# A change to a kernel

A Trainium2 kernel in raw Bass. Each change is traced through the code before it is run; then its result is given, and at the end why.

## The inputs

From the reference program:

~~~python
kernel_name = 'mk_perceiver_d1_seqx_r2_258c3a'
~~~

The reference program's inputs, by name, type and shape:

~~~text
x: float32 [16, 64, 512]
ctx_1024: float32 [16, 1601, 512]
mask_BxSxS2_ik1: int32 [16, 64, 1601]
L0_xattn_gamma: float32 [512]
L0_xattn_beta: float32 [512]
L0_attn_W_qkv: float32 [1536, 512]
L0_attn_W_out: float32 [512, 512]
L0_ffn_router_w: float32 [8, 512]
L0_ffn_expert_w1: float32 [8, 2048, 512]
L0_ffn_expert_w2: float32 [8, 512, 2048]
~~~

## The kernel

This version passes the check below. Parts that the changes do not touch are left out, as marked.

~~~python
from contextlib import ExitStack
import concourse.bass as bass
from concourse import mybir
ALU = mybir.AluOpType
ACT = mybir.ActivationFunctionType
AX = mybir.AxisListType
F32 = mybir.dt.float32
F32R = mybir.dt.float32r
I32 = mybir.dt.int32
P = 128
BATCH, SEQ, D = 16, 64, 512
T = 1601
TILES = BATCH * SEQ // P
KC = D // P
BLK = 512
CHUNKS = -(-T // P)
T_REST = T - (CHUNKS - 1) * P
NBLK = -(-T // BLK)
# ... lines 19 to 22 left out
TOP_K = 2
TOKENS = TILES * P
SLOTS = (TOP_K * TOKENS + EXPERTS * (P - 1)) // P
ROOM = TOKENS // P + 1
PLACES = EXPERTS * ROOM
ROW = 16
WIDTHS = (288, 320, 288, 272, 256, 248, 240, 240)
# ... lines 30 to 35 left out
UP_BANKS = 3
TURN = 7
# ... lines 38 to 44 left out
C_ID, C_TRI, C_ONE, C_ME, C_SPARE, C_EXP = 0, P, 2 * P, 3 * P, 3 * P + 1, 3 * P + 2
# ... lines 46 to 51 left out
RESTS = 3
LAST = TILES - 1
def fill_order():
# ... lines 55 to 57 left out
    for kind in ("xq", "rest0", "rest1", "qr"):
# ... lines 59 to 62 left out
    for kind in ("xq", "rest0", "rest1"):
        yield kind, 1, 0
    for r in range(1, TILES):
        for n in range(NBLK):
            yield "p", r - 1, n
        for kind, t in (("logit", r - 3), ("xn", r - 2), ("qr", r), ("rank", r - 3), ("g", r - 2), ("s", r - 2),
                        ("u", r - 2), ("pt", r - 2), ("out", r - 2), ("xq", r + 1), ("rest0", r + 1),
                        ("rest1", r + 1), ("xr", r - 2)):
            if 0 <= t < TILES:
                yield kind, t, 0
# ... lines 73 to 81 stand in the diff
def by_act(kind, t, n):
    if kind == "xn":
        return t != LAST
    return n % 2 == 0 if kind in ("wq", "wk", "m") else kind not in ("out", "qr", "logit", "rank", "pt")
ACTS = [by_act(kind, t, n) for kind, t, n in FILLS]
def filled_at(kind, t, n=0):
    return FILL[kind, t, n] + 1
def copied_at(kind, t, n=0):
    i = FILL[kind, t, n]
    return ACTS[i], ACTS[:i + 1].count(ACTS[i])
def bank_at(kind, t, n=0):
    return NBLK + FILL[kind, t, n] % BANKS
def bank_before(kind, t, n=0):
# ... lines 95 to 102 left out
        self.engine, self.semaphore, self.before, self.n = engine, semaphore, 0, 0
    def then_next(self, instruction):
        instruction.then_inc(self.semaphore, 1)
        self.n += 1
        self.engine.wait_ge(self.semaphore, self.before + self.n)
    def enter(self, turn, per_turn):
        self.start = self.before + self.n
        self.before, self.n, self.per_turn = turn * per_turn + self.start, 0, per_turn
    def leave(self, turns):
        assert self.n == self.per_turn, self.n
        self.before, self.n = self.start + turns * self.per_turn, 0
def tiles_in(width):
    return [(a, min(P, width - a)) for a in range(0, width, P)]
PER_CHUNK = [FC] * len(KINDS)
# ... lines 117 to 122 stand in the diff
class Window:
    def __init__(self, kind, turn=None):
        self.kind, self.turn, self.width = kind, turn, KINDS[kind]
        self.tiles = tiles_in(self.width)
        self.turned = self.width > 2 * P
        self.par, self.ring = kind % 2, kind % 4
    def at(self, per_window, k=0):
        base = sum(per_window[:self.kind]) + k
        return base if self.turn is None else self.turn * per_window[self.kind] + base
STATIC = [Window(kind) for kind in range(EXPERTS)]
# ... lines 133 to 138 left out
def yb_of(w, t):
    return (w.at(PER_TILE, t)) % 2 if w.turn is None else 0
def adds_before(w, half):
    if w.turn is None:
# ... lines 143 to 150 stand in the diff
    same = [v for v in STATIC[:w.kind] if not v.turned and (w.turned or v.par == w.par)]
    return same[-1].at(PER_TILE, len(same[-1].tiles)) if same else 0
def build(nc, x, ctx_in, ctx_turned, mask, gamma, beta, w_qkv, w_out, w_router, w1, w2, consts, acc):
    tokens_x = nc.dram_tensor("tokens_x", (TOKENS + P, D), F32, kind="Internal").ap()
    slots_m = nc.dram_tensor("slots_m", (PLACES * P, ROW), F32, kind="Internal").ap()
    with ExitStack() as stack:
        def sb(name, shape, dt=F32):
            return stack.enter_context(nc.sbuf_tensor(name, shape, dt))
        def sem(name):
            return stack.enter_context(nc.semaphore(name))
# ... lines 161 to 164 left out
        zeros = sb("zeros", [P, D])
        row_no = sb("row_no", [P, PLACES], I32)[:]
        with nc.sbuf_tensor("arena", [P, 45704], F32) as arena:
            pass
        with (nc.sbuf_tensor("before_raw", [P, 13312], F32), nc.sbuf_tensor("w_raw_a", [P, 6, WBLK], F32) as w_raw_a,
              nc.sbuf_tensor("w_raw_b", [P, 2, WBLK], F32) as w_raw_b):
            pass
        high_c = sb("high_c", [P, 2, WBLK], F32R)
        h_ring = sb("h_ring", [P, RING, 2, WIDEST], F32R)
# ... lines 174 to 195 left out
        ident = cst[:, C_ID:C_ID + P]
        before_me = cst[:, C_TRI:C_TRI + P]
        ones = cst[:, C_ONE:C_ONE + P]
# ... lines 199 to 206 left out
        xn = arena[:, 4096:4608]
# ... lines 208 to 210 left out
        xr = [arena[:, 6144 + i * D:6144 + (i + 1) * D] for i in range(2)]
        xrT = view(7168, KC, P)
# ... lines 213 to 227 left out
        xq = arena[:, 40064:40064 + D]
        att = arena[:, 40576:40576 + D]
        gam = arena[:, 41088:41088 + D]
# ... lines 231 to 236 stand in the diff
        w_raw = [w_raw_a[:, j, :] for j in range(6)] + [w_raw_b[:, j, :] for j in range(2)]
        w_low = [low_a[:, j, :] for j in range(6)] + [low_b[:, j, :] for j in range(2)]
# ... lines 239 to 246 left out
        at = [0]
        def rt(*dims):
            n = dims[0] * (dims[1] if len(dims) == 2 else 1)
            a = route[:, at[0]:at[0] + n]
            at[0] += n
            return a.rearrange("p (a b) -> p a b", a=dims[0]) if len(dims) == 2 else a
        logit, logit2, tmp, rank = rt(EXPERTS), rt(EXPERTS), rt(EXPERTS), rt(EXPERTS)
# ... lines 254 to 256 left out
        both = [rt(EXPERTS) for _ in range(2)]
        cum = [rt(EXPERTS) for _ in range(TILES + 1)]
# ... lines 259 to 263 left out
        ahead = [rt(3, ROW) for _ in range(4)]
        room_row, capacity = rt(EXPERTS), rt(EXPERTS)
        count, key, place = rt(EXPERTS), rt(EXPERTS), rt(EXPERTS)
        pairs, pairs2 = rt(EXPERTS, EXPERTS), rt(EXPERTS, EXPERTS)
        order_f, count_p, over, lots, base = (rt(EXPERTS) for _ in range(5))
        step_order, step_base, ends = rt(EXPERTS), rt(EXPERTS), rt(EXPERTS + 1)
        over_i, lots_i = rt(EXPERTS).bitcast(I32), rt(EXPERTS).bitcast(I32)
        order_i, row_i = rt(EXPERTS).bitcast(I32), rt(EXPERTS).bitcast(I32)
# ... lines 272 to 277 stand in the diff
        def bank(i, n=1):
            return ps[:, i * BLK:(i + n) * BLK]
        x_in, x1_in, x_rest_in, cst_in, gb_in = sem("x_in"), sem("x1_in"), sem("x_rest_in"), sem("cst_in"), sem("gb_in")
        wq_in, wk_in, wv_in, wo_in, rw_in = sem("wq_in"), sem("wk_in"), sem("wv_in"), sem("wo_in"), sem("rw_in")
        ctx_here = [sem(f"ctx_here{b}") for b in range(NBLK - 1)]
        ctx_last_here = [sem(f"ctx_last_here{b}") for b in range(NBLK - 1)]
        ctxT_here = [sem(f"ctxT_here{b}") for b in range(NBLK - 1)]
# ... lines 285 to 288 left out
        filled = sem("filled")
# ... lines 290 to 292 left out
        masked = sem("masked")
        negtop_ready = sem("negtop_ready")
        exp_done = sem("exp_done")
        pv_block = sem("pv_block")
# ... lines 297 to 303 stand in the diff
        top_ready = sem("top_ready")
        xn2_ready = sem("xn2_ready")
# ... lines 306 to 308 left out
        sent, acc_set = sem("sent"), sem("acc_set")
        count_done = sem("count_done")
        places_free = sem("places_free")
        x_out = [sem(f"x_out{i}") for i in range(2)]
# ... lines 313 to 318 stand in the diff
        x_turned, x_high_ready, x_ready = sem("x_turned"), sem("x_high_ready"), sem("x_ready")
        up_done, gelu_done = sem("up_done"), sem("gelu_done")
        h_high_ready, h_ready = sem("h_high_ready"), sem("h_ready")
# ... lines 322 to 332 left out
        def wait_past(eng, semaphore, value):
            if not isinstance(value, int) or value > 0:
                eng.wait_ge(semaphore, value)
        def tile_of(j):
            return res[:, j * D:(j + 1) * D]
        def runs(j):
            return 0 <= j < TILES
        def carry_waits(dve):
            dve.memset(small[:, 20:21], 0.0)
        def carry_pool_waits(pool, own, column=22):
# ... lines 343 to 347 left out
        def wait_copied(eng, kind, t, n=0):
# ... lines 349 to 351 left out
        def _(sp):
# ... lines 353 to 361 left out
            def load_rest(p):
                if p >= RESTS:
                    sp.wait_ge(pv_block, summed_at(p - RESTS, NBLK - 1))
# ... lines 365 to 377 left out
            def store_sum(t):
                act, count = copied_at("out", t)
                sp.wait_ge(copied[act], count)
                sp.dma_start(acc[t * P:(t + 1) * P, :], tile_of(t)).then_inc(acc_set, 16)
            def store_token(t):
                sp.wait_ge(xn2_ready, t + 1)
                sp.dma_start(tokens_x[t * P:(t + 1) * P, :], xr[t % 2]).then_inc(x_out[t % 2], 16)
# ... lines 385 to 393 left out
            sp.wait_ge(filled, filled_at("wk", 0, KC - 1))
            sp.dma_start(raw_v, w_qkv[:, 2 * WBLK:].rearrange("p (k h) -> p k h", k=KC)).then_inc(wv_in, 16)
            sp.dma_start(raw_out, w_out.rearrange("p (k h) -> p k h", k=KC)).then_inc(wo_in, 16)
            load_mask(1)
# ... lines 398 to 405 stand in the diff
                         x[2 * P:, :].rearrange("(t p) d -> p t d", p=P)).then_inc(x_rest_in, 16)
            load_rest(2)
            load_mask(2)
            sp.wait_ge(filled, filled_at("vo", 0, KC - 1))
            load_ctx(0, 1)
            load_ctx(0, 2)
            for r in range(1, TILES):
                if runs(r + 1):
# ... lines 414 to 421 stand in the diff
                        load_rest(r + 2)
                if r == LAST:
                    for blk in range(NBLK - 1):
# ... lines 425 to 439 stand in the diff
            sp.wait_ge(order_ready, 1)
            for w in STATIC[1:]:
                e = sp.value_load(order_i[0:1, w.kind:w.kind + 1], min_val=0, max_val=EXPERTS - 1)
                before = STATIC[w.kind - 1]
# ... lines 444 to 460 left out
        def _(pool):
            own = Steps(pool, p_own)
            def bounds(p):
# ... lines 464 to 467 left out
                pool.tensor_scalar(bound, mask_sb, 0, MASKED - LIMIT, ALU.is_equal, ALU.mult).then_inc(bound_ready, 1)
            def add_bias(j):
                pool.wait_ge(xq_ready, j + 1)
                carry_pool_waits(pool, own)
                pool.tensor_tensor(tile_of(j), tile_of(j), bet, ALU.add).then_inc(biased, 1)
            def places_kept(t):
                pool.wait_ge(sent, t * (16 * TOP_K))
                if t < LAST:
                    pool.tensor_tensor(small[:, 40 + t:41 + t], small[:, 21:22], small[:, 21:22], ALU.add
                                       ).then_inc(places_free, 1)
            def send(t):
                par = t % 2
                if 1 <= t < LAST:
                    places_kept(t)
                pool.wait_ge(gates_ready, t + 1)
                pool.wait_ge(pos_ready, t + 1)
                carry_pool_waits(pool, own)
                for n in range(TOP_K):
                    where = bass.IndirectOffsetOnAxis(ap=pos[par][:, n:n + 1], axis=0)
                    pool.indirect_dma_start(out=slots_m, out_offset=where, in_=meta[par][:, n, :], in_offset=None
                                            ).then_inc(sent, 16)
            pool.iota(row_no, pattern=[[1, PLACES]], base=0, channel_multiplier=PLACES).then_inc(row_counted, 1)
            own.then_next(pool.memset(small[:, 21:22], 0.0))
            for n in range(2):
                pool.memset(small[:, 24 + n:25 + n], 0.0).then_inc(places_free, 1)
            bounds(0)
# ... lines 494 to 522 stand in the diff
                for t, (a, m) in enumerate(w.tiles):
                    pool.wait_ge(y_ready, w.at(PER_TILE, t + 1))
                    carry_pool_waits(pool, own)
                    pool.indirect_dma_start(
                        out=acc, out_offset=bass.IndirectOffsetOnAxis(ap=ahead[w.ring][:, t, :].bitcast(I32)[0:m, 1:2],
                                                                      axis=0),
# ... lines 529 to 535 stand in the diff
                if w.kind == 2:
                    pool.wait_ge(acc_set, 16 * (TILES + 1))
                if w.kind >= 2:
                    add(STATIC[w.kind - 2])
            pool.wait_ge(more_ready, 1)
            more = in_use(pool)
            add(STATIC[-2])
# ... lines 543 to 557 left out
        def _(pe):
            att_ps = bank(NBLK - 1)
            def open_fill(kind, t, n=0):
                if (prev := bank_before(kind, t, n)) is not None:
                    act, count = prev
                    pe.wait_ge(copied[act], count)
                return bank(bank_at(kind, t, n))
            def turn_weights(kind, raw, hc):
                o = open_fill(kind, 0, hc)
                for k in range(KC):
                    mm = pe.transpose(o[:, k * P:(k + 1) * P], raw[:, k, hc * P:(hc + 1) * P], ident)
                mm.then_inc(filled, 1)
            def fold(kind, left, right):
                for m in range(KC):
                    o = open_fill(kind, 0, m)
                    for hc in range(KC):
                        mm = pe.matmul(o, left[:, hc, m * P:(m + 1) * P], right[:, hc, :],
                                       start=(hc == 0), stop=(hc == KC - 1))
                    mm.then_inc(filled, 1)
            def turn_rows(kind, t, rows):
                o = open_fill(kind, t)
                for k in range(KC):
                    mm = pe.transpose(o[:, k * P:(k + 1) * P], rows[:, k * P:(k + 1) * P], ident)
# ... lines 581 to 584 left out
            def turn_rest(p):
                pe.wait_ge(rest_here[p % RESTS], p // RESTS * 32 + 32)
                for b in range(2):
                    o = open_fill(f"rest{b}", p)
                    for k in range(KC):
                        mm = pe.transpose(o[:, k * P:k * P + T_REST], rest[p % RESTS][0:T_REST, b, k * P:(k + 1) * P],
                                          ident[0:T_REST, 0:T_REST])
                    mm.then_inc(filled, 1)
            def scores(p, blk):
# ... lines 594 to 598 left out
                for k in range(KC):
                    for b in range(2):
                        mm = pe.matmul(bank(blk)[64 * b:64 * b + 64, :], xqT[:, k, 64 * b:64 * b + 64],
                                       ctxT[blk][:, b, k, :], start=(k == 0), stop=(k == KC - 1))
                mm.then_inc(scored, 1)
            def rest_scores(p):
                wait_copied(pe, "rest1", p)
                o = open_fill("qr", p)
                for k in range(KC):
                    for b in range(2):
                        mm = pe.matmul(o[64 * b:64 * b + 64, 0:T_REST], xqT[:, k, 64 * b:64 * b + 64],
                                       ctxT_rest[:, b, k, :], start=(k == 0), stop=(k == KC - 1))
                mm.then_inc(filled, 1)
            def turn_prob(j):
                pe.wait_ge(exp_done, j + 1)
                for n, blk in enumerate(PV_ORDER):
                    o = open_fill("p", j, n)
                    for c in range(4 * blk, min(4 * blk + 4, CHUNKS)):
                        m = P if c < CHUNKS - 1 else T_REST
                        rows = prob_by_row[:, blk, c % 4, :] if blk < NBLK - 1 else prob[:, c * P:T]
                        mm = pe.transpose(o[0:m, (c % 4) * P:(c % 4 + 1) * P], rows, ident)
                    mm.then_inc(filled, 1)
            def sums(j, blk):
# ... lines 622 to 632 left out
                for c in chunks:
                    m = P if c < CHUNKS - 1 else T_REST
                    for b in range(2):
                        here = ctxb_last if j == LAST else ctxb
                        rows = here[blk][:, b, c % 4, :] if blk < NBLK - 1 else rest[j % RESTS][0:T_REST, b, :]
                        mm = pe.matmul(att_ps[64 * b:64 * b + 64, :], probT[0:m, c, 64 * b:64 * b + 64], rows,
# ... lines 639 to 644 left out
            def keys(t):
                wait_copied(pe, "xn", t)
                o = open_fill("g", t)
                for hc in range(KC):
                    for k in range(KC):
                        mm = pe.matmul(o[:, hc * P:(hc + 1) * P], scores_w[:, k, hc * P:(hc + 1) * P], xnT[:, k, :],
                                       start=(k == 0), stop=(k == KC - 1))
                mm.then_inc(filled, 1)
            def own_scores(t):
                wait_copied(pe, "g", t)
                o = open_fill("s", t)
                for k in range(KC):
                    for b in range(2):
                        q = slice(64 * b, 64 * b + 64)
                        mm = pe.matmul(o[q, q], gT[:, k, q], xnT[:, k, q], start=(k == 0), stop=(k == KC - 1))
                mm.then_inc(filled, 1)
            def values(t):
                wait_copied(pe, "xn", t)
                o = open_fill("u", t)
                for k in range(KC):
                    mm = pe.matmul(o, xnT[:, k, :], values_w[:, k, :], start=(k == 0), stop=(k == KC - 1))
                mm.then_inc(filled, 1)
            def turn_own_probs(t):
                wait_copied(pe, "s", t)
                o = open_fill("pt", t)
                pe.transpose(o[:, 0:P], pr, ident).then_inc(filled, 1)
            def weigh(t):
                wait_copied(pe, "pt", t)
                wait_copied(pe, "u", t)
                o = open_fill("out", t)
                pe.matmul(o, prT, uu, start=True, stop=True).then_inc(filled, 1)
            def turn_second(t):
                pe.wait_ge(xn2_ready, t + 1)
                turn_rows("xr", t, xr[t % 2])
            def router(t):
                wait_copied(pe, "xr", t)
                if t == 0:
                    pe.wait_ge(rw_in, 16)
                o = open_fill("logit", t)
                for k in range(KC):
                    mm = pe.matmul(o[:, 0:EXPERTS], xrT[:, k, :], rw_sb[:, k, :], start=(k == 0), stop=(k == KC - 1))
                mm.then_inc(filled, 1)
            def ranks(t):
# ... lines 688 to 698 stand in the diff
                turn_weights("wq", raw_q, hc)
            pe.wait_ge(wk_in, 16)
# ... lines 701 to 757 left out
            ranks(LAST - 2)
# ... lines 759 to 761 left out
            values(LAST - 1)
            turn_own_probs(LAST - 1)
# ... lines 764 to 792 stand in the diff
            def turn_y(w, t):
                a, m = w.tiles[t]
# ... lines 795 to 797 left out
                else:
                    pe.wait_ge(y_ready, w.at(PER_TILE, t))
                for d in range(KC):
                    mm = pe.transpose(bank(TURN)[0:m, d * P:(d + 1) * P], yT[:, d, a:a + m], ident)
                mm.then_inc(y_turned, 1)
            def up(w, c):
                f, q = divmod(c, 4)
# ... lines 805 to 811 stand in the diff
                    wait_past(pe, gelu_done, w.at(PER_CHUNK, 0))
                o = bank(c % UP_BANKS)[:, 0:w.width]
                high, low = xT_parts[w.par]
                for k in range(KC):
# ... lines 816 to 818 left out
                    mm = pe.matmul(o, w_low[2 * f][:, cols], high[:, k, 0:w.width], start=False, stop=(k == KC - 1))
                mm.then_inc(up_done, 1)
            def down(w, c):
# ... lines 822 to 825 left out
                if c == 0:
                    wait_past(pe, yT_by_act, w.at(PER_TURNED))
                    wait_past(pe, yT_by_dve, w.at(PER_TURNED))
                    wait_past(pe, y_ready, w.at(PER_TILE) if w.turn is not None else y_free(w))
# ... lines 830 to 832 left out
                if w.turned:
                    for d in range(KC):
# ... lines 835 to 838 left out
                        mm = pe.matmul(o, low[:, cols], h_high[:, 0:w.width], start=False, stop=final)
                else:
                    cols = slice(q * BLK, (q + 1) * BLK)
                    for t, (a, m) in enumerate(w.tiles):
                        o = bank(y_bank(w, t))[0:m, :]
                        pe.matmul(o, h_high[:, a:a + m], high[:, cols], start=first, stop=False)
                        pe.matmul(o, h_high[:, a:a + m], low[:, cols], start=False, stop=False)
                        mm = pe.matmul(o, h_low[:, a:a + m], high[:, cols], start=False, stop=final)
# ... lines 847 to 855 stand in the diff
                for c in range(FC):
                    up(w, c)
# ... lines 858 to 861 left out
                    if c in (3, 5, 7) and last and last.turned and (c - 3) // 2 < len(last.tiles):
                        turn_y(last, (c - 3) // 2)
                    if c in (9, 11, 13) and then and (c - 9) // 2 < len(then.tiles):
                        if c == 9 and last and last.turned:
                            pe.wait_ge(y_ready, last.at(PER_TILE, len(last.tiles)))
# ... lines 867 to 884 left out
        def _(act):
            def copy_fill(kind, t, dst, n=0, shown=None):
                act.wait_ge(filled, filled_at(kind, t, n))
                o = bank(bank_at(kind, t, n))
                act.copy(dst, shown(o) if shown else o).then_inc(copied[True], 1)
            def by_chunk(o):
# ... lines 891 to 919 left out
            def gate_exp(t):
                act.wait_ge(ratio_set, t + 1)
                nc.scalar.activation(ratio[t % 2], ratio[t % 2], ACT.Exp).then_inc(ratio_ready, 1)
# ... lines 923 to 961 left out
            for j in range(2):
                split_high(STATIC[0], j)
            copy_fill("xn", LAST - 1, xnT, shown=by_chunk)
            copy_fill("g", LAST - 1, gT, shown=by_chunk)
            own_exps(LAST - 1)
            copy_fill("u", LAST - 1, uu)
            act.wait_ge(pv_block, NBLK * TILES)
# ... lines 969 to 979 stand in the diff
                wait_past(act, h_ready, w.at(PER_CHUNK, c - 1))
                nc.scalar.activation(hid[:, c % 2, 0:w.width], bank(c % UP_BANKS)[:, 0:w.width], ACT.Gelu).then_inc(gelu_done, 1)
            def high_h(w, c):
                act.wait_ge(gelu_done, w.at(PER_CHUNK, c + 1))
                wait_past(act, down_done, w.at(PER_CHUNK, c - RING + 1))
# ... lines 985 to 992 stand in the diff
                wait_past(act, y_turned, w.at(PER_TURNED_TILE))
# ... lines 994 to 1001 stand in the diff
                for c in range(FC):
                    gelu(w, c)
# ... lines 1004 to 1006 left out
                    if (due := block_due(w.kind, c)):
                        split_high(STATIC[due[0]], due[1])
# ... lines 1009 to 1024 left out
        def _(dve):
# ... lines 1026 to 1048 left out
            def copy_fill(kind, n, dst):
                dve.wait_ge(filled, filled_at(kind, 0, n))
                dve.tensor_copy(dst, bank(bank_at(kind, 0, n))).then_inc(copied[False], 1)
            def queries(p):
                dve.wait_ge((x_in, x1_in, x_rest_in)[min(p, 2)], 16)
                if p >= 1:
                    dve.wait_ge(filled, filled_at("xq", p - 1))
                normalize(xq, tile_of(p)).then_inc(xq_ready, 1)
            def softmax(j):
                dve.wait_ge(bound_ready, j + 1)
                if j >= 1:
                    dve.wait_ge(filled, filled_at("p", j - 1, NBLK - 1))
                for a, b, blk in ((0, 2 * BLK, 1), (2 * BLK, 3 * BLK, 2)):
                    dve.wait_ge(scored, scored_at(j, blk))
                    dve.scalar_tensor_tensor(out=prob[:, a:b], in0=bound[:, a:b], scalar=LIMIT, in1=ps[:, a:b],
                                             op0=ALU.add, op1=ALU.min).then_inc(masked, 1)
                dve.wait_ge(filled, filled_at("qr", j))
# ... lines 1066 to 1068 left out
                dve.wait_ge(masked, j * 2 + 2)
                wait_copied(dve, "qr", j)
                own.then_next(dve.tensor_reduce(top, prob, AX.X, ALU.max))
                dve.tensor_scalar(negtop[:, j % 2:j % 2 + 1], top, -1.0, None, ALU.mult).then_inc(negtop_ready, 1)
            def attended(j):
                dve.wait_ge(exp_done, j + 1)
                own.then_next(dve.reciprocal(inv, rowsum[:, j % 2:j % 2 + 1]))
                dve.wait_ge(pv_block, j * NBLK + NBLK)
# ... lines 1077 to 1079 left out
                own.then_next(dve.tensor_tensor(rstd, rstd, inv, ALU.mult))
                dve.scalar_tensor_tensor(out=att, in0=bank(NBLK - 1), scalar=mv[:, 0:1], in1=gam,
                                         op0=ALU.subtract, op1=ALU.mult).then_inc(att_read, 1)
                dve.wait_ge(att_read, j + 1)
                dve.wait_ge(biased, j + 1)
                dve.scalar_tensor_tensor(out=tile_of(j), in0=att, scalar=rstd, in1=tile_of(j),
                                         op0=ALU.mult, op1=ALU.add).then_inc(res1, 1)
# ... lines 1087 to 1093 stand in the diff
            def tops(t):
                dve.wait_ge(filled, filled_at("s", t))
                o = bank(bank_at("s", t))
# ... lines 1097 to 1099 left out
                dve.tensor_scalar(own_negtop, own_top, -SCALE, None, ALU.mult).then_inc(top_ready, 1)
            def copy_pt(t):
                wait_copied(dve, "s", t)
                own.then_next(dve.reciprocal(own_inv, own_sum))
                dve.wait_ge(filled, filled_at("pt", t))
                dve.tensor_copy(prT, bank(bank_at("pt", t))[:, 0:P]).then_inc(copied[False], 1)
            def second_norm(t):
                dve.wait_ge(filled, filled_at("out", t))
                dve.scalar_tensor_tensor(out=tile_of(t), in0=bank(bank_at("out", t)), scalar=own_inv,
                                         in1=tile_of(t), op0=ALU.mult, op1=ALU.add).then_inc(copied[False], 1)
                wait_copied(dve, "out", t)
                if t >= 2:
                    dve.wait_ge(filled, filled_at("xr", t - 2))
                    dve.wait_ge(x_out[t % 2], t // 2 * 16)
                normalize(xr[t % 2], tile_of(t)).then_inc(xn2_ready, 1)
            def route_first(t):
                par = t % 2
                dve.wait_ge(filled, filled_at("logit", t))
                dve.tensor_copy(logit, bank(bank_at("logit", t))[:, 0:EXPERTS]).then_inc(copied[False], 1)
                wait_copied(dve, "logit", t)
                src = logit
                for n in range(TOP_K):
                    own.then_next(dve.tensor_reduce(best[:, n:n + 1], src, AX.X, ALU.max))
                    if n == 1:
                        dve.tensor_tensor(ratio[par], best[:, 1:2], best[:, 0:1], ALU.subtract).then_inc(ratio_set, 1)
                    own.then_next(dve.scalar_tensor_tensor(out=tmp, in0=src, scalar=best[:, n:n + 1], in1=expert_key,
                                                           op0=ALU.is_equal, op1=ALU.mult))
                    own.then_next(dve.tensor_reduce(low, tmp, AX.X, ALU.min))
                    own.then_next(dve.tensor_scalar(pick[par][n], tmp, low, None, ALU.is_equal))
                    if n == 0:
                        own.then_next(dve.scalar_tensor_tensor(out=logit2, in0=pick[par][0], scalar=-HUGE, in1=logit,
                                                               op0=ALU.mult, op1=ALU.add))
                        src = logit2
                own.then_next(dve.tensor_tensor(both[par], pick[par][0], pick[par][1], ALU.add))
                dve.tensor_tensor(cum[t + 1], cum[t], both[par], ALU.add).then_inc(picked, 1)
            def gates(t):
                par = t % 2
                dve.wait_ge(places_free, t + 1)
                own.then_next(dve.tensor_copy(meta_i[par][:, :, 1], token.to_broadcast([P, TOP_K])))
                own.then_next(dve.tensor_scalar(token, token, float(P), None, ALU.add))
                dve.wait_ge(ratio_ready, t + 1)
                own.then_next(dve.tensor_scalar(low, ratio[par], 1.0, None, ALU.add))
                own.then_next(dve.reciprocal(meta[par][:, 0, 0:1], low))
                dve.tensor_tensor(meta[par][:, 1, 0:1], ratio[par], meta[par][:, 0, 0:1], ALU.mult).then_inc(gates_ready, 1)
            def route_second(t):
                par = t % 2
                dve.wait_ge(filled, filled_at("rank", t))
                dve.tensor_tensor(rank, bank(bank_at("rank", t))[:, 0:EXPERTS], room_row, ALU.add).then_inc(copied[False], 1)
                wait_copied(dve, "rank", t)
                own.then_next(dve.tensor_tensor(ranked, picks[par],
# ... lines 1150 to 1155 stand in the diff
            queries(0)
            dve.memset(zeros[:], 0.0).then_inc(zero_set, 1)
            own.then_next(dve.memset(nobody, 0.0))
# ... lines 1159 to 1162 left out
            dve.tensor_scalar(nobody[:, :, 1].bitcast(I32), row_no, float(TOKENS), None, ALU.add
                              ).then_inc(zero_set, 1)
# ... lines 1165 to 1192 left out
            for j in range(2):
                split_low(STATIC[0], j)
            gates(LAST - 2)
            route_second(LAST - 2)
            attended(LAST)
            tops(LAST - 1)
            first_norm(LAST)
            copy_pt(LAST - 1)
# ... lines 1201 to 1216 stand in the diff
                                                   op0=ALU.mult, op1=ALU.subtract))
            own.then_next(dve.memset(key[:, 0:1], HUGE))
# ... lines 1219 to 1221 left out
            own.then_next(dve.tensor_reduce(place, pairs, AX.X, ALU.add))
# ... lines 1223 to 1228 left out
            dve.tensor_scalar(row_i, order_f, float(ROOM * P), None, ALU.mult).then_inc(order_ready, 1)
# ... lines 1230 to 1251 left out
            def count_places():
# ... lines 1253 to 1257 left out
                own.then_next(dve.scalar_tensor_tensor(out=more_f, in0=taken, scalar=float(P), in1=more_f,
                                                       op0=ALU.mult, op1=ALU.add))
                dve.tensor_scalar(more_at, more_f, base[:, 0:1], float((PLACES - 1) * P), ALU.add, ALU.min
                                  ).then_inc(more_ready, 1)
            def low_h(w, c):
                dve.wait_ge(h_high_ready, w.at(PER_CHUNK, c + 1))
                dve.tensor_tensor(h_ring[:, c % RING, 1, 0:w.width], hid[:, c % 2, 0:w.width],
# ... lines 1265 to 1272 stand in the diff
                wait_past(dve, y_turned, w.at(PER_TURNED_TILE))
                for d in range(2, KC):
                    dve.tensor_copy(yT[:, d, 0:w.width], bank(UP_BANKS + d)[:, 0:w.width]).then_inc(yT_by_dve, 1)
            def gate(w, t):
                a, m = w.tiles[t]
# ... lines 1278 to 1280 left out
                else:
# ... lines 1282 to 1285 left out
                    y = bank(y_bank(w, t))[0:m, :]
                dve.wait_ge(m_here, w.at(PER_WINDOW, 1) * 16)
                if w.turn is None:
                    wait_past(dve, added[yb_of(w, t)], w.at(PER_TILE, t) // 2 * 16)
# ... lines 1290 to 1303 stand in the diff
                        if last.turned:
                            keep_y(last)
                        else:
                            for t in range(len(last.tiles)):
                                gate(last, t)
                    if (due := block_due(w.kind, c)):
                        split_low(STATIC[due[0]], due[1])
# ... lines 1311 to 1366 left out
~~~

## The check

Each version is built for the chip and then run in the instruction-level simulator with its race detector on. The run must end, and the outputs must be finite and agree with the reference within bounds. A version can fail by a data race, a semaphore race, a deadlock, NaN or inf, wrong values, a read of memory that it has not written, or a refusal by the build. The simulator fills memory that was never written with NaN and refuses most reads of bytes that still belong to an earlier tile.

## Change 1, to the kernel above

~~~diff
--- before.py
+++ after.py
@@ -73,9 +73,9 @@
     for n in range(NBLK):
         yield "p", LAST, n
     for kind, t in (("logit", LAST - 2), ("xn", LAST - 1), ("rank", LAST - 2), ("g", LAST - 1), ("s", LAST - 1),
-                    ("u", LAST - 1), ("pt", LAST - 1), ("xn", LAST), ("out", LAST - 1), ("g", LAST), ("s", LAST),
-                    ("u", LAST), ("pt", LAST), ("xr", LAST - 1), ("out", LAST), ("logit", LAST - 1),
-                    ("xr", LAST), ("rank", LAST - 1), ("logit", LAST), ("rank", LAST)):
+                    ("u", LAST - 1), ("pt", LAST - 1), ("xn", LAST), ("out", LAST - 1), ("g", LAST),
+                    ("xr", LAST - 1), ("s", LAST), ("logit", LAST - 1), ("u", LAST), ("pt", LAST),
+                    ("rank", LAST - 1), ("out", LAST), ("xr", LAST), ("logit", LAST), ("rank", LAST)):
         yield kind, t, 0
 FILLS = list(fill_order())
 FILL = {key: i for i, key in enumerate(FILLS)}
@@ -117,6 +117,7 @@
 PER_BLOCK = [WB] * len(KINDS)
 PER_WINDOW = [1] * len(KINDS)
 PER_TILE = [len(tiles_in(width)) for width in KINDS]
+PER_X = [KC] + PER_TILE[1:]
 PER_THIRD = [[int(len(tiles_in(width)) > t) for width in KINDS] for t in range(3)]
 PER_TURNED = [2 * int(width > 2 * P) for width in KINDS]
 PER_TURNED_TILE = [len(tiles_in(width)) * int(width > 2 * P) for width in KINDS]
@@ -143,8 +144,6 @@
         return (w.at(PER_TILE) + 1 - half) // 2
     return STATIC_ADDS[half] + (w.turn if half == 0 else 0)
 STATIC_ADDS = [(sum(PER_TILE[:EXPERTS]) + 1 - half) // 2 for half in range(2)]
-def turn_bank(w, t):
-    return TURN if w.kind or t == 0 else UP_BANKS + t - 1
 def y_bank(w, t):
     return UP_BANKS + 2 * w.par + t
 def y_free(w):
@@ -231,6 +230,9 @@
         bet = arena[:, 41600:41600 + D]
         ctxT_rest = view(42112, 2, KC, T_REST)
         rest = [view(42632 + i * 2 * D, 2, D) for i in range(RESTS)]
+        hot = [arena[:, 42632 + i * WIDTHS[0]:42632 + (i + 1) * WIDTHS[0]] for i in range(2)]
+        place_no = arena[:, 45000:45000 + WIDTHS[0]]
+        place_no_i = arena[:, 45000 + WIDTHS[0]:45000 + 2 * WIDTHS[0]].bitcast(I32)
         yb = [yb_space[:, i * D:(i + 1) * D] for i in range(2)]
         xg = [rows_space[:, t, :] for t in range(3)]
         xT_parts = [[xT[:, par, part, :].rearrange("p (k t) -> p k t", k=KC) for part in range(2)] for par in range(2)]
@@ -272,6 +274,7 @@
         past, weighed = rt(MORE, EXPERTS), rt(MORE, EXPERTS)
         taken, more_f = rt(MORE), rt(MORE)
         used = rt(1).bitcast(I32)
+        hot_place = rt(1)
         more_e, more_at = rt(MORE).bitcast(I32), rt(MORE).bitcast(I32)
         assert at[0] <= 1400
         ps = stack.enter_context(nc.psum_tensor("ps", [P, 8 * BLK], F32))
@@ -297,7 +300,7 @@
         att_read = sem("att_read")
         res1 = sem("res1")
         row_counted = sem("row_counted")
-        zero_set, zero_out = sem("zero_set"), sem("zero_out")
+        zero_set, zero_out, spare_out = sem("zero_set"), sem("zero_out"), sem("spare_out")
         biased = sem("biased")
         pr_clear = sem("pr_clear")
         xn_ready = sem("xn_ready")
@@ -313,6 +316,7 @@
         order_ready, more_ready = sem("order_ready"), sem("more_ready")
         row_steps = sem("row_steps")
         m_here = sem("m_here")
+        places_listed, early_here, hot_ready = sem("places_listed"), sem("early_here"), sem("hot_ready")
         x_here = [sem(f"x_here{t}") for t in range(3)]
         raw_here = [sem(f"raw_here{j}") for j in range(WB)]
         w_high_ready, w_ready = sem("w_high_ready"), sem("w_ready")
@@ -398,8 +402,6 @@
             load_turned(1, 0)
             sp.wait_ge(zero_set, 2)
             sp.dma_start(slots_m.rearrange("(p s) d -> p s d", p=P), nobody).then_inc(zero_out, 16)
-            sp.dma_start(tokens_x[TOKENS:TOKENS + P, :], zeros[:]).then_inc(zero_out, 16)
-            sp.dma_start(acc[TOKENS:TOKENS + P, :], zeros[:]).then_inc(acc_set, 16)
             load_turned(1, 1)
             load_turned(1, 2)
             sp.dma_start(res[:, 2 * D:].rearrange("p (t d) -> p t d", d=D),
@@ -414,8 +416,6 @@
                     for blk in range(NBLK - 1):
                         load_turned(r + 1, blk)
                 for blk in range(NBLK - 1):
-                    if r < LAST and blk == NBLK - 2 and runs(r - 2):
-                        store_sum(r - 2)
                     load_ctx(r, blk)
                     if blk == 0 and runs(r + 2):
                         load_mask(r + 2)
@@ -425,15 +425,20 @@
                         sp.wait_ge(pv_block, summed_at(LAST - 1, blk))
                         load_block(sp, 0, 2 * blk)
                         load_block(sp, 0, 2 * blk + 1)
-                    store_sum(r - 2)
                 if runs(r - 2):
                     store_token(r - 2)
             sp.wait_ge(pv_block, summed_at(LAST, 0))
             for j in range(6, WB):
                 load_block(sp, 0, j)
+            for t in range(LAST - 1, TILES + 1):
+                sp.dma_start(tokens_x[t * P:(t + 1) * P, :], zeros[:]).then_inc(spare_out, 16)
+            sp.dma_start(acc[TOKENS:TOKENS + P, :], zeros[:]).then_inc(acc_set, 16)
+            for t in range(LAST - 1):
+                store_sum(t)
+            sp.wait_ge(spare_out, 3 * 16)
             for t in (LAST - 1, LAST):
+                store_token(t)
                 store_sum(t)
-                store_token(t)
             sp.wait_ge(acc_set, 16 * (TILES + 1))
             for par in range(2):
                 sp.wait_ge(x_out[par], 16 * (TILES // 2))
@@ -494,29 +499,43 @@
             pool.wait_ge(gb_in, 32)
             add_bias(0)
             bounds(1)
-            pool.wait_ge(zero_out, 32)
+            pool.wait_ge(zero_out, 16)
             for r in range(1, TILES):
                 add_bias(r)
                 if runs(r + 1):
                     bounds(r + 1)
                 if runs(r - 3):
                     send(r - 3)
-            for t in range(LAST - 2, TILES):
-                send(t)
-            places_kept(TILES)
             rows = Steps(pool, row_steps)
-            def fetch(w, row):
+            def table(w, row, ring, here):
                 n = len(w.tiles)
-                pool.dma_start(ahead[w.ring][:, 0:n, :], slots_m[bass.ds(row, n * P), :].rearrange("(t p) d -> p t d", p=P)
-                               ).then_inc(m_here, 16)
-                wait_past(pool, x_turned, w.at(PER_TILE))
-                pool.wait_ge(m_here, w.at(PER_WINDOW, 1) * 16)
+                pool.dma_start(ahead[ring][:, 0:n, :], slots_m[bass.ds(row, n * P), :].rearrange("(t p) d -> p t d", p=P)
+                               ).then_inc(here, 16)
+            def gather(w, ring):
                 for t, (a, m) in enumerate(w.tiles):
                     carry_pool_waits(pool, rows, 27)
                     pool.indirect_dma_start(
                         out=xg[t][0:m, :], out_offset=None, in_=tokens_x,
-                        in_offset=bass.IndirectOffsetOnAxis(ap=ahead[w.ring][:, t, :].bitcast(I32)[0:m, 1:2], axis=0)
+                        in_offset=bass.IndirectOffsetOnAxis(ap=ahead[ring][:, t, :].bitcast(I32)[0:m, 1:2], axis=0)
                     ).then_inc(x_here[t], 16)
+            def fetch(w, row):
+                table(w, row, w.ring, m_here)
+                pool.wait_ge(x_turned, w.at(PER_X))
+                pool.wait_ge(m_here, w.at(PER_WINDOW, 1) * 16)
+                gather(w, w.ring)
+            send(LAST - 2)
+            pool.iota(place_no_i, pattern=[[1, WIDTHS[0]]], base=1, channel_multiplier=0).then_inc(places_listed, 1)
+            pool.wait_ge(sent, (LAST - 1) * 16 * TOP_K)
+            table(STATIC[0], 0, 3, early_here)
+            pool.wait_ge(pv_block, NBLK * TILES)
+            for par in range(2):
+                pool.wait_ge(x_out[par], 16 * (TILES // 2 - 1))
+            pool.wait_ge(spare_out, 3 * 16)
+            pool.wait_ge(early_here, 16)
+            gather(STATIC[0], 3)
+            for t in range(LAST - 1, TILES):
+                send(t)
+            places_kept(TILES)
             def add(w):
                 for half in range(2):
                     wait_past(pool, added[half], adds_before(w, half) * 16)
@@ -529,7 +548,7 @@
                         in_=yb[yb_of(w, t)][0:m, :], in_offset=None, compute_op=ALU.add).then_inc(added[yb_of(w, t)], 16)
             for par in range(2):
                 pool.wait_ge(x_out[par], 16 * (TILES // 2))
-            fetch(STATIC[0], 0)
+            table(STATIC[0], 0, STATIC[0].ring, m_here)
             pool.wait_ge(order_ready, 1)
             for w in STATIC[1:]:
                 fetch(w, pool.value_load(row_i[0:1, w.kind:w.kind + 1], min_val=0, max_val=(EXPERTS - 1) * ROOM * P))
@@ -688,11 +707,27 @@
                 par = t % 2
                 pe.wait_ge(picked, t + 1)
                 o = open_fill("rank", t)[:, 0:EXPERTS]
-                pe.matmul(o, before_me, both[par], start=True, stop=False)
-                pe.matmul(o, ones, cum[t], start=False, stop=True).then_inc(filled, 1)
-            def keep_busy(n):
+                pe.matmul(o, ones, cum[t], start=True, stop=False)
+                pe.matmul(o, before_me, both[par], start=False, stop=True).then_inc(filled, 1)
+            def first_rows():
+                pe.wait_ge(masked, 2 * TILES)
+                pe.wait_ge(att_read, TILES)
+                w = STATIC[0]
+                for t, (a, m) in enumerate(w.tiles):
+                    pe.wait_ge(x_here[t], w.at(PER_THIRD[t], 1) * 16)
+                    for k in range(KC):
+                        pe.matmul(bank(k)[:, a:a + m], xg[t][0:m, k * P:(k + 1) * P], ident[0:m, 0:m],
+                                  start=(t == 0), stop=False)
+            def hot_rows(t):
+                pe.wait_ge(hot_ready, t - LAST + 2)
+                for k in range(KC):
+                    mm = pe.matmul(bank(k)[:, 0:WIDTHS[0]], xr[t % 2][:, k * P:(k + 1) * P], hot[t % 2],
+                                   start=False, stop=(t == LAST))
+                    if t == LAST:
+                        mm.then_inc(x_turned, 1)
+            def keep_busy(n, o):
                 for _ in range(n):
-                    pe.transpose(bank(0)[:, 0:P], ident, ident)
+                    pe.transpose(o[:, 0:P], ident, ident)
             pe.wait_ge(cst_in, 16)
             pe.wait_ge(wq_in, 16)
             for hc in range(KC):
@@ -764,29 +799,30 @@
             turn_first(LAST)
             weigh(LAST - 1)
             keys(LAST)
+            turn_second(LAST - 1)
             own_scores(LAST)
+            router(LAST - 1)
             values(LAST)
             turn_own_probs(LAST)
-            turn_second(LAST - 1)
+            ranks(LAST - 1)
             weigh(LAST)
-            router(LAST - 1)
-            keep_busy(22)
+            first_rows()
+            hot_rows(LAST - 1)
             turn_second(LAST)
-            keep_busy(12)
-            ranks(LAST - 1)
+            keep_busy(4, open_fill("logit", LAST))
             router(LAST)
-            keep_busy(18)
+            keep_busy(18, open_fill("rank", LAST))
             ranks(LAST)
+            hot_rows(LAST)
             for kind, t, n in FILLS[-BANKS:]:
                 wait_copied(pe, kind, t, n)
             pe.matmul(bank(6)[:, 0:EXPERTS], ones, cum[TILES], start=True, stop=True).then_inc(count_done, 1)
-            keep_busy(72)
+            keep_busy(6, bank(TURN))
             def turn_x(w, t):
                 a, m = w.tiles[t]
                 pe.wait_ge(x_here[t], w.at(PER_THIRD[t], 1) * 16)
-                if w.kind:
-                    pe.wait_ge(x_ready, w.at(PER_TILE, t))
-                o = bank(turn_bank(w, t))
+                pe.wait_ge(x_ready, w.at(PER_X, t))
+                o = bank(TURN)
                 for k in range(KC):
                     mm = pe.transpose(o[:, k * P:k * P + m], xg[t][0:m, k * P:(k + 1) * P], ident[0:m, 0:m])
                 mm.then_inc(x_turned, 1)
@@ -805,7 +841,7 @@
                 if q == 0:
                     pe.wait_ge(w_ready, w.at(PER_BLOCK, 2 * f + 1))
                 if c == 0:
-                    pe.wait_ge(x_ready, w.at(PER_TILE, len(w.tiles)))
+                    pe.wait_ge(x_ready, w.at(PER_X, PER_X[w.kind]))
                 if c >= UP_BANKS:
                     pe.wait_ge(gelu_done, w.at(PER_CHUNK, c - UP_BANKS + 1))
                 else:
@@ -847,9 +883,6 @@
                         if final and w.kind == EXPERTS - 1 and t == 0:
                             mm.then_inc(first_tile_done, 1)
                 mm.then_inc(down_done, 1)
-            for t in range(len(STATIC[0].tiles)):
-                turn_x(STATIC[0], t)
-                keep_busy(4)
             for w in STATIC:
                 last = STATIC[w.kind - 1] if w.kind else None
                 then = STATIC[w.kind + 1] if w.kind + 1 < EXPERTS else None
@@ -969,11 +1002,12 @@
             for j in range(2, 4):
                 split_high(STATIC[0], j)
             copy_fill("g", LAST, gT, shown=by_chunk)
+            copy_fill("xr", LAST - 1, xrT, shown=by_chunk)
             own_exps(LAST)
+            gate_exp(LAST - 1)
             copy_fill("u", LAST, uu)
-            copy_fill("xr", LAST - 1, xrT, shown=by_chunk)
+            act.wait_ge(filled, filled_at("logit", LAST - 1))
             copy_fill("xr", LAST, xrT, shown=by_chunk)
-            gate_exp(LAST - 1)
             gate_exp(LAST)
             def gelu(w, c):
                 act.wait_ge(up_done, w.at(PER_CHUNK, c + 1))
@@ -985,8 +1019,8 @@
                 act.copy(h_ring[:, c % RING, 0, 0:w.width], hid[:, c % 2, 0:w.width]).then_inc(h_high_ready, 1)
             def high_x(w, t):
                 a, m = w.tiles[t]
-                act.wait_ge(x_turned, w.at(PER_TILE, t + 1))
-                act.copy(xT_parts[w.par][0][:, :, a:a + m], bank(turn_bank(w, t)).rearrange("p (k t) -> p k t", k=KC)[:, :, 0:m]
+                act.wait_ge(x_turned, w.at(PER_X, t + 1))
+                act.copy(xT_parts[w.par][0][:, :, a:a + m], bank(TURN).rearrange("p (k t) -> p k t", k=KC)[:, :, 0:m]
                          ).then_inc(x_high_ready, 1)
             def keep_y(w):
                 act.wait_ge(down_done, w.at(PER_CHUNK, FC))
@@ -994,8 +1028,11 @@
                 for d in range(2):
                     act.copy(yT[:, d, 0:w.width], bank(UP_BANKS + d)[:, 0:w.width]).then_inc(yT_by_act, 1)
             nc.scalar.activation(small[:, 26:27], half, ACT.Gelu)
-            for t in range(len(STATIC[0].tiles)):
-                high_x(STATIC[0], t)
+            for k in range(KC):
+                act.wait_ge(x_turned, k + 1)
+                act.copy(xT_parts[0][0][:, k, 0:WIDTHS[0]], bank(k)[:, 0:WIDTHS[0]]).then_inc(x_high_ready, 1)
+            for par in range(2):
+                act.wait_ge(x_out[par], 16 * (TILES // 2))
             for w in STATIC:
                 last = STATIC[w.kind - 1] if w.kind else None
                 then = STATIC[w.kind + 1] if w.kind + 1 < EXPERTS else None
@@ -1087,7 +1124,7 @@
             def first_norm(t):
                 dve.wait_ge(res1, t + 1)
                 if t == 0:
-                    dve.wait_ge(zero_out, 32)
+                    dve.wait_ge(zero_out, 16)
                 if t >= 1:
                     dve.wait_ge(filled, filled_at("xn", t - 1))
                 normalize(xn, tile_of(t)).then_inc(xn_ready, 1)
@@ -1150,6 +1187,12 @@
                                                 rank.unsqueeze(1).to_broadcast([P, TOP_K, EXPERTS]), ALU.mult))
                 own.then_next(dve.tensor_reduce(posf, ranked, AX.X, ALU.add))
                 dve.tensor_copy(pos[par], posf).then_inc(pos_ready, 1)
+            def hot_places(t):
+                par = t % 2
+                dve.wait_ge(filled, filled_at("rank", t))
+                own.then_next(dve.scalar_tensor_tensor(out=hot_place, in0=bank(bank_at("rank", t))[:, 0:1], scalar=1.0,
+                                                       in1=both[par][:, 0:1], op0=ALU.add, op1=ALU.mult))
+                dve.tensor_scalar(hot[par], place_no, hot_place, None, ALU.is_equal).then_inc(hot_ready, 1)
             def split_low(w, j):
                 dve.wait_ge(w_high_ready, w.at(PER_BLOCK, j + 1))
                 dve.tensor_tensor(w_low[j], w_raw[j], w_high[j].bitcast(F32), ALU.subtract).then_inc(w_ready, 1)
@@ -1201,16 +1244,24 @@
             dve.wait_ge(filled, filled_at("xn", LAST))
             dve.tensor_copy(xnT, bank(bank_at("xn", LAST)).rearrange("p (k t) -> p k t", k=KC)).then_inc(copied[False], 1)
             second_norm(LAST - 1)
+            dve.wait_ge(places_listed, 1)
+            own.then_next(dve.tensor_copy(place_no, place_no_i))
             tops(LAST)
+            route_first(LAST - 1)
+            copy_pt(LAST)
+            gates(LAST - 1)
+            hot_places(LAST - 1)
+            route_second(LAST - 1)
+            second_norm(LAST)
             split_low(STATIC[0], 2)
-            copy_pt(LAST)
-            second_norm(LAST)
-            route_first(LAST - 1)
-            gates(LAST - 1)
-            route_second(LAST - 1)
             route_first(LAST)
+            hot_places(LAST)
+            route_second(LAST)
             gates(LAST)
-            route_second(LAST)
+            for k in range(KC):
+                dve.wait_ge(x_high_ready, k + 1)
+                dve.tensor_tensor(xT_parts[0][1][:, k, 0:WIDTHS[0]], bank(k)[:, 0:WIDTHS[0]],
+                                  xT_parts[0][0][:, k, 0:WIDTHS[0]].bitcast(F32), ALU.subtract).then_inc(x_ready, 1)
             dve.wait_ge(count_done, 1)
             own.then_next(dve.tensor_copy(count, bank(6)[:, 0:EXPERTS]))
             own.then_next(dve.scalar_tensor_tensor(out=key, in0=count, scalar=float(EXPERTS), in1=expert_key,
@@ -1265,8 +1316,8 @@
                                   h_ring[:, c % RING, 0, 0:w.width].bitcast(F32), ALU.subtract).then_inc(h_ready, 1)
             def low_x(w, t):
                 a, m = w.tiles[t]
-                dve.wait_ge(x_high_ready, w.at(PER_TILE, t + 1))
-                dve.tensor_tensor(xT_parts[w.par][1][:, :, a:a + m], bank(turn_bank(w, t)).rearrange("p (k t) -> p k t", k=KC)[:, :, 0:m],
+                dve.wait_ge(x_high_ready, w.at(PER_X, t + 1))
+                dve.tensor_tensor(xT_parts[w.par][1][:, :, a:a + m], bank(TURN).rearrange("p (k t) -> p k t", k=KC)[:, :, 0:m],
                                   xT_parts[w.par][0][:, :, a:a + m].bitcast(F32), ALU.subtract).then_inc(x_ready, 1)
             def keep_y(w):
                 dve.wait_ge(down_done, w.at(PER_CHUNK, FC))
@@ -1290,14 +1341,13 @@
                 else:
                     dve.wait_ge(added[0], adds_before(w, 0) * 16)
                 dve.tensor_scalar(yb[yb_of(w, t)][0:m, :], y, ahead[w.ring][0:m, t, 0:1], None, ALU.mult).then_inc(y_ready, 1)
-            split_low(STATIC[0], 3)
-            for t in range(len(STATIC[0].tiles)):
-                low_x(STATIC[0], t)
             for w in STATIC:
                 last = STATIC[w.kind - 1] if w.kind else None
                 then = STATIC[w.kind + 1] if w.kind + 1 < EXPERTS else None
                 for c in range(FC):
                     low_h(w, c)
+                    if w.kind == 0 and c == 1:
+                        split_low(w, 3)
                     if w.kind == 0 and c in COUNT_AT:
                         (count_lots, count_steps, count_places)[COUNT_AT.index(c)]()
                     if c == 1 and last:
~~~

### Trace

1. Hunks in order.
- Fill tail reordered (PSUM banks 4..7).
- PER_X added, `turn_bank` removed.
- `hot`, `place_no`, `place_no_i` laid over `rest`; `hot_place` = `rt(1)`.
- Semaphores `spare_out`, `places_listed`, `early_here`, `hot_ready`.
- SP: zero stores and `store_sum` moved; tokens_x tiles 6..8 zeroed.
- Pool: `fetch` split; early table into ring 3, early gather before `send(6)`.
- PE: `first_rows` and `hot_rows` in banks 0..3; new `keep_busy` targets.
- ACT and DVE: reordered tails, per-k split of xT; `split_low(w, 3)` moved to c == 1.

2. Fill order. TILES = 8, LAST = 7, NBLK = 4, so fills use banks 4..7 with period 4. The tail is xn7, out6, g7, xr6, s7, logit6, u7, pt7, rank6, out7, xr7, logit7, rank7. PE calls: keys(7), turn_second(6), own_scores(7), router(6), values(7), turn_own_probs(7), ranks(6), weigh(7), turn_second(7), router(7), ranks(7): the same sequence. ACT copies g7, xr6, s7 (in `own_exps`), u7, xr7. DVE copies xn7, out6, logit6, pt7, rank6, out7, logit7, rank7. Both follow FILLS, so `copied_at` counts name the right copies.

3. Is there a cycle in the tail? s7 needs the bank of xn7, and logit6 that of out6; both are copied before `tops(LAST)`. `gate_exp(6)` stands before u7 on ACT and needs `route_first(6)`, hence logit6, hence xr6, which ACT copied earlier. `ranks(6)` needs picked 7, given before `copy_pt(7)`. `hot_rows(6)` needs hot_ready 1, hence rank6, which PE issues earlier. `second_norm(7)` needs out7, issued before `first_rows`. Every edge points backwards.

4. Does Pool's early gather stall the chain? `send(5)` needs gates_ready 6 and pos_ready 6, both from earlier DVE code. Pool then waits sent 192, pv_block 32, x_out 48 on each parity (tiles 0..5) and spare_out 48. SP issues the three zero stores before waiting on any new token. `gates(6)` needs places_free 7 = 2 + places_kept(1..5). `gates(7)` needs 8, from `send(6)`, which runs `places_kept(6)` before waiting on gates_ready 7. No loop closes.

5. `route_second(LAST)` now precedes `gates(LAST)`, whose places_free wait used to protect `pos[1]` from the scatters of send(5). Can `pos[1]` be rewritten too soon? `hot_places(7)` waits `filled` for rank7. PE reaches ranks(7) only after `first_rows`, which waits x_here; those gathers were issued after `pool.wait_ge(sent, (LAST - 1) * 16 * TOP_K)` = 192, which is all of sends 0..5. So the old readers are finished. `pos[0]` in `route_second(6)` follows `gates(6)`, with sent at least 160, covering send(4).

6. Overlay. `hot` spans 42632..43208, inside rest[0] (to 43656), whose last use is p = 6; DVE passed pv_block 32 in attended(7). `place_no` and `place_no_i` span 45000..45576, inside rest[2] (44680..45704), last used for p = 5; Pool's iota follows `send(5)`, which depends on attended(5). DVE waits `places_listed` before converting. What `rows_space` and `xT` overlay is left out.

7. PSUM accumulation. 288 gives tiles (0,128), (128,128), (256,32). `start=(t == 0)` clears the whole bank's bits on all four quadrants, as the Trainium skill's PSUM page states for a zero region, and the t = 1 and t = 2 matmuls overwrite clear columns. `hot_rows` then adds over columns 0:288, all set. Banks 0..2 were drained by `masked` 16 and bank 3 by att_read 8. Router and rank matmuls between them use banks 4..7, so no start flag disturbs the sum.

8. Values. The early table holds tokens of tiles 0..5; other places still name spare rows, which are zeroed. `hot_place` is (rank + 1) for tokens picking expert 0, else 0; `place_no` is 1..288, so each late token of expert 0 selects its one column and others none. The base of expert 0 is row 0, matching `table(STATIC[0], 0, ...)`. All hot operands are fp32; DVE reads one PSUM tensor per instruction.

9. Counters. x_turned and x_ready rise by 4 for kind 0; kind 1 starts at `w.at(PER_X)` = 4. ACT reads bank k after x_turned k + 1 while PE writes later banks; DVE follows x_high_ready. `up` at c = 0 waits x_ready 4 before reusing bank 0. `keep_busy` writes only banks whose `open_fill` wait has passed, and bank 7 after all last copies. Down chunk 0 needs h_ready, after DVE's copy of `count` from bank 6.

10. m_here: table 0 is no longer awaited before table 1 is issued, so both can be in flight. Can DVE's wait for 16 in `gate(STATIC[0])` be met by a mixture? The DMA page warns of exactly that. Kind 0 is turned, so its gate comes during kind 1, after `low_h` of kind 1, which needs up(1,0), x_here of kind 1, and Pool's own wait for 32. Both tables have landed by then; the mixture is harmless.

11. Other shared counts: x_out 48 on Pool cannot mix with tile 6 or 7, since `second_norm` of those waited 48 first. spare_out and acc_set are awaited only at full totals. zero_out 16 matches its one remaining store.

12. The early gather reads `tokens_x` while `store_token(6)` and `store_token(7)` may write tiles 6 and 7, with nothing ordering them. Rows actually named are 0..767 and spare rows, since only sends 0..5 landed before the early table. The zero stores to tiles 6 and 7 are ordered ahead of both. The bytes are disjoint; only a detector charging the gather with the whole tensor would object. The unchanged pair of scatters in one `send` to whole `slots_m` is likewise unordered, which suggests, without proof, that ranges are not charged whole.

13. `split_low(w, 3)` at c == 1 gives its w_ready before down needs block 3 at c = 4; `block_due` is left out. ACT's added x_out waits protect late xr readers from later buffers. The `at[0] <= 1400` total cannot be formed.

14. No certain fault is found. The riskiest access is the early gather beside the late token stores, closed by sent 192 limiting the named rows. A pass is forecast, with a data race there as the main alternative.

Verdict before the run: it passes the check (chance of passing: 66 in 100).

### Result

The version passed the check. It also gave the right result on a Trainium2 chip.

## Why change 1 passed

A near version failed with a data race:

~~~text
RaceCondition: Single-core race (core 0)
WRITE(h_ring) without proper synchronization with prior op READ(arena) that updates x_out0 to 64, but this WRITE only waited on x_out0 >= 48. The prior op is SDMA packets on HWDGE queue of SP (qSPDynamicHW) engines 0,1,2,3,4,5,6,7,8,9,10,11,12,13,14,15 (#149 on engine 0).
Prior Instruction I-275 :  SP DMACopy wait:S[xn2_ready]>=7 out=[dt.float32@tokens_x_set+393216:[[512, 128], [1, 512]]] in=[dt.float32@arena_set+6144:[[45704, 128], [1, 512]]] queue=qSPDynamicHW mode=Copy oob_is_err=True cce_op=AluOpType.bypass single_packet=False ant_dge_precooked=True  update:S[x_out0]+=16
[cut]
~~~

From that version to this one:

~~~diff
--- before.py
+++ after.py
@@ -431,12 +431,13 @@
             for j in range(6, WB):
                 load_block(sp, 0, j)
-            sp.dma_start(tokens_x[TOKENS:TOKENS + P, :], zeros[:]).then_inc(spare_out, 16)
+            for t in range(LAST - 1, TILES + 1):
+                sp.dma_start(tokens_x[t * P:(t + 1) * P, :], zeros[:]).then_inc(spare_out, 16)
             sp.dma_start(acc[TOKENS:TOKENS + P, :], zeros[:]).then_inc(acc_set, 16)
             for t in range(LAST - 1):
                 store_sum(t)
+            sp.wait_ge(spare_out, 3 * 16)
             for t in (LAST - 1, LAST):
                 store_token(t)
                 store_sum(t)
-            sp.wait_ge(spare_out, 16)
             sp.wait_ge(acc_set, 16 * (TILES + 1))
             for par in range(2):
@@ -530,5 +531,5 @@
             for par in range(2):
                 pool.wait_ge(x_out[par], 16 * (TILES // 2 - 1))
-            pool.wait_ge(spare_out, 16)
+            pool.wait_ge(spare_out, 3 * 16)
             pool.wait_ge(early_here, 16)
             gather(STATIC[0], 3)
@@ -1031,4 +1032,6 @@
                 act.wait_ge(x_turned, k + 1)
                 act.copy(xT_parts[0][0][:, k, 0:WIDTHS[0]], bank(k)[:, 0:WIDTHS[0]]).then_inc(x_high_ready, 1)
+            for par in range(2):
+                act.wait_ge(x_out[par], 16 * (TILES // 2))
             for w in STATIC:
                 last = STATIC[w.kind - 1] if w.kind else None
~~~

The place likeliest to break is the reuse of `arena` bytes by `h_ring`. `arena` is released before `h_ring` is allocated, and `xr[0]` starts at arena column 6144, the offset in the message.

Before the change, Pool waited `x_out` for 16 * (8 // 2) = 64 on both parities before the first fetch. That wait reached ACT's first `high_h` through `x_here`, `x_turned`, `x_ready`, `up_done` and `gelu_done`. The change lets the early gather go at 48, and Pool's wait for 64 now stands after it, off that chain. `hot_rows` orders PE's reads of `xr`, not SP's store.

The near version lacked ACT's waits. Its message names the store of tile 6 (393216 / 512 = 768, the first row of tile 6), raising `x_out0` to 64, against a write of `h_ring` that had waited only for 48. The passing version adds `act.wait_ge(x_out[par], 16 * (TILES // 2))` before the expert loop, so `high_h` follows both last token stores; DVE's `low_h` follows through `h_high_ready`.

The rule, that an engine rewrites a buffer only once its DMA reader is known to be complete, as its full completion count shows, comes from the message and agrees with the Trainium skill's DMA page. The near version on a chip: not run.

The trace in hindsight. The forecast was right. Step 13 holds the deciding line, "ACT's added x_out waits protect late xr readers from later buffers", but gives it one clause and never follows how 64 used to reach ACT; step 14 ranks the early gather higher. The period of 4 banks in step 2 rests on the unprinted value of `BANKS`; the `h_ready` wait in step 9 and the `w_ready` for `down` in step 13 rest on left-out lines. The pass settles step 12's doubt for the checker: the gather of `tokens_x` beside the stores of tiles 6 and 7 was not flagged. It also settles steps 5 and 10 there; the chip result shows right values.

To carry over. When a wait on a DMA's completion is weakened or moved so that work may start early, list every later write that relied on it through other engines, especially into buffers that alias the DMA's source, and find the new wait that orders each.
